# A change to a kernel

A Trainium2 kernel in raw Bass. Each change is traced through the code before it is run; then its result is given, and at the end why.

## The inputs

The reference program's inputs, by name, type and shape:

~~~text
x: float32 [4, 512, 512]
ctx_512: float32 [4, 512, 128]
L0_xattn_Wq: float32 [128, 128]
L0_xattn_Wk: float32 [128, 128]
L0_xattn_gamma_raw: float32 []
L0_ffn_router_w: float32 [8, 512]
L0_ffn_gate_w: float32 [8, 1024, 512]
L0_ffn_up_w: float32 [8, 1024, 512]
L0_ffn_down_w: float32 [8, 512, 1024]
~~~

## The kernel

This version passes the check below. Parts that the changes do not touch are left out, as marked.

~~~python
from contextlib import ExitStack
import concourse.bass as bass
from concourse import mybir
from concourse.alu_op_type import AluOpType as ALU
F32, BF16, I32, I8 = mybir.dt.float32, mybir.dt.bfloat16, mybir.dt.int32, mybir.dt.int8
ACT = mybir.ActivationFunctionType
AX = mybir.AxisListType
P = 128
EPS = 1e-5
MAGIC = 1.5 * 2.0 ** 23
LOWEST = -3.0e38
class Chain:
    def __init__(self, eng, sem):
        self.eng, self.sem, self.n = eng, sem, 0
# ... lines 15 to 17 left out
    def note(self, ins):
        ins.then_inc(self.sem, 1)
        self.n += 1
    def settle(self):
        self.eng.wait_ge(self.sem, self.n)
    def after(self, mark):
        self.eng.wait_ge(self.sem, mark)
# ... lines 25 to 28 left out
def build(nc, x, ctxT, wqT, wkT, gamma, routerT, gateT, upT, downT, out):
    B, N, H = x.shape
    D = wqT.shape[0]
    E = routerT.shape[-1]
    I = gateT.shape[-1]
    RT = N // P
    KH, KI = H // P, I // P
    T = B * N
    TT = T // P
    TOPK = 2
    KEEP = max(1, int(N * 0.3))
    ROUNDS = -(-KEEP // 8)
# ... lines 41 to 47 stand in the diff
    WLEN = KH * I
    NW = E * MATS
# ... lines 50 to 56 stand in the diff
    out_t = out.rearrange("b (t p) h -> (b t) p h", p=P)
    x1_t = x1d[:, :].rearrange("(t p) h -> t p h", p=P)
    weights_dram = tuple(w.rearrange("e p k n -> e p (k n)") for w in (gateT, upT, downT))
    ctx = ExitStack()
    with ctx:
        def sb(name, shape, dt=F32):
            return ctx.enter_context(nc.sbuf_tensor(name, shape, dt))
        def sem(name):
            return ctx.enter_context(nc.semaphore(name))
        bank = [ctx.enter_context(nc.psum_tensor(f"bank{i}", [P, 512], F32)) for i in range(8)]
        w8 = sb("w8", [P, NW, WLEN], I8)
        arena_w = sb("arena_w", [P, 2 * MATS * WLEN], BF16)
# ... lines 69 to 73 left out
        ones_f = sb("ones_f", [P, P])
# ... lines 75 to 81 left out
        abs_part = sb("abs_part", [P, NW])
        wmean = sb("wmean", [P, NW])
        wscale = sb("wscale", [P, NW])
        iota_i = sb("iota_i", [P, E + 1 + TILES], I32)
        iota_e = sb("iota_e", [P, E])
# ... lines 87 to 101 stand in the diff
        small = sb("small", [P, 8, TT])
        m_b = sb("m_b", [P, TT, E], BF16)
        st = sb("st", [P, 2, TT, 6])
# ... lines 105 to 109 left out
        b1 = sb("b1", [P, TT])
        a_ln2 = sb("a_ln2", [P, TT])
        b_ln2 = sb("b_ln2", [P, TT])
        now = sb("now", [P, 2, TT])
# ... lines 114 to 121 left out
        m8 = sb("m8", [P, RT, 8])
# ... lines 123 to 125 left out
        stage = [arena_w[:, 2 * s * WLEN:2 * (s + 1) * WLEN].bitcast(F32) for s in range(STAGES)]
        slot_w = arena_w[:, :]
        used = [0]
        def carve(n):
            o = used[0]
            used[0] += n
            assert used[0] <= ARENA, used[0]
            return arena[:, o:o + n]
        x_all = carve(TT * H).rearrange("p (t h) -> p t h", t=TT)
# ... lines 135 to 137 left out
        k_sb = [carve(N) for _ in range(2)]
        sig = carve(RT * N).rearrange("p (t n) -> p t n", t=RT)
        ctx_sb = [carve(N) for _ in range(2)]
        junk = [sig[:, t, :] for t in range(RT)]
        w_junk = arena[:, qk_at:qk_at + WLEN // 4].bitcast(I8)
        used[0] = scratch
        xq_f = carve(TT * ROW).rearrange("p (t h) -> p t h", t=TT)
        xq = xq_f.bitcast(BF16)
# ... lines 146 to 159 stand in the diff
        xT = carve(H // 2).bitcast(BF16).rearrange("p (k n) -> p k n", k=KH)
        relu_sb = [carve(512) for _ in range(2)]
        sq_sb = [carve(512) for _ in range(2)]
        act_sb = carve(I)
# ... lines 164 to 177 left out
        s_masks = sem("masks_made")
        s_pool_order = sem("pool_order")
        s_dve_order = sem("dve_order")
# ... lines 181 to 183 left out
        s_w_in = [sem(f"weights_in{s}") for s in range(STAGES)]
        s_gamma = sem("gamma_sigmoid")
# ... lines 186 to 189 left out
        s_sim_copied = sem("sim_copied")
        s_stats = sem("batch_statistics")
        s_searched = sem("thresholds_searched")
        s_flags = sem("flags_summed")
        s_slow = sem("slow_order")
# ... lines 195 to 200 stand in the diff
        s_ln2 = sem("ln2_coefs")
        s_h = sem("h_ready")
        s_h_max = sem("h_magnitudes")
        s_h_quant = sem("h_quantised")
        s_hT = sem("h_transposed")
        s_hT_copied = sem("h_transpose_copied")
        s_logits = sem("logits_ready")
# ... lines 208 to 212 left out
        s_scattered = sem("rows_scattered")
        s_abs = sem("abs_sums")
# ... lines 215 to 224 stand in the diff
        s_xr_in = [sem(f"routed_rows_in{s}") for s in range(2)]
        s_xt = sem("routed_transposed")
# ... lines 227 to 238 left out
        s_yb = [sem(f"second_rows_in{s}") for s in range(2)]
        s_x1r = [sem(f"x1_back{s}") for s in range(2)]
# ... lines 241 to 252 stand in the diff
        PAIRS = (LOOP_TO - LOOP_FROM) // 2
        @block.sync
        def _(sp):
            for s in s_y_stored:
                sp.sem_inc(s, 16)
            sp.dma_start(wq_sb[:, :], wqT).then_inc(s_const_in, 16)
# ... lines 259 to 269 stand in the diff
                sp.dma_start(ctx_sb[b % 2], ctxT[b]).then_inc(s_ctx_in[b % 2], 16)
                sp.dma_start(x_all[:, b * RT:(b + 1) * RT, :],
# ... lines 272 to 285 stand in the diff
            def step(i, par, store=True, load=True):
                if load:
                    sp.wait_ge(s_xt_copied, i + 1)
                    load_rows(i + 2, par)
# ... lines 290 to 303 left out
            for t in range(TT):
                if t >= 2:
                    sp.wait_ge(s_sum, t - 1)
                else:
                    for u in range(2):
                        sp.wait_ge(s_y_stored[u], 16 + 16 * ((TILES + 1 - u) // 2))
                sp.dma_start(x1r[t % 2], x1_t[t]).then_inc(s_x1r[t % 2], 16)
                if t >= 1:
                    sp.wait_ge(s_sum, t)
                    sp.dma_start(out_t[t - 1], o_sb[(t - 1) % 2]).then_inc(s_out, 16)
            sp.wait_ge(s_sum, TT)
            sp.dma_start(out_t[TT - 1], o_sb[(TT - 1) % 2]).then_inc(s_out, 16)
            sp.wait_ge(s_out, 16 * TT)
        @block.gpsimd
        def _(pool):
            order = Chain(pool, s_pool_order)
            for m in (ident_f, ident_b):
                order.note(pool.memset(m[:, :], 0.0))
# ... lines 322 to 327 stand in the diff
            order.settle()
            for m in (ident_f, ident_b):
                pool.affine_select(out=m[:, :], in_=m[:, :], compare_op=ALU.not_equal, fill=1.0, base=0,
                                   pattern=[[-1, P]], channel_multiplier=1).then_inc(s_masks, 1)
# ... lines 332 to 341 stand in the diff
                    pool.wait_ge(s_slot_free, e - 1)
                order.settle()
                if e:
                    pool.wait_ge(s_expanded, 16 * e)
# ... lines 346 to 377 stand in the diff
                if t >= 2:
                    pool.wait_ge(s_sum, t - 1)
# ... lines 380 to 396 stand in the diff
                    b = 2 * b2 + u
                    q_bank, k_bank = bank[2 * u], bank[2 * u + 1]
                    pe.wait_ge(s_ctx_in[u], 16 * b2 + 16)
                    nc.tensor.matmul(q_bank[:, :], wq_sb[:, :], ctx_sb[u], start=True, stop=True)
                    nc.tensor.matmul(k_bank[:, :], wk_sb[:, :], ctx_sb[u], start=True, stop=True).then_inc(s_qk, 1)
                    pe.wait_ge(s_qk_copied, 2 * b + 2)
                    for t in range(RT):
                        pe.wait_ge(s_sim_copied, RT * b + t + 1)
                        nc.tensor.matmul(bank[4 + t % 2][:, :], q_sb[u][:, t * P:(t + 1) * P], k_sb[u],
                                         start=True, stop=True).then_inc(s_sim, 1)
# ... lines 407 to 440 stand in the diff
                    u, into = t % 2, bank[2 + t % 2]
                    pe.wait_ge(s_h, RT * b + t + 1)
                    pe.wait_ge(s_hT_copied, RT * b + t + 1)
                    for k in range(KH):
                        last = nc.tensor.transpose(into[:, k * P:(k + 1) * P],
                                                   h_sb[half][:, t, k * P:(k + 1) * P], ident_f[:, :])
                    last.then_inc(s_hT, 1)
                    pe.wait_ge(s_hT_copied, 2 + RT * b + t + 1)
                    for k in range(KH):
                        last = nc.tensor.matmul(logit_bank[:, bass.ds((b * RT + t) * E, E)], hT[u][:, k, :],
                                                router_sb[:, k, :], start=(k == 0), stop=(k == KH - 1))
                    last.then_inc(s_logits, 1)
            pe.wait_ge(s_choice, 1)
            rows = TT * E
# ... lines 455 to 459 left out
                                 start=False, stop=(s == TT - 1))
            for t in range(TT):
# ... lines 462 to 472 stand in the diff
                for k in range(KH):
                    last = nc.tensor.transpose(xT_bank[:, k * P:(k + 1) * P], xr[par][:, k * P:(k + 1) * P],
                                               ident_b[:, :])
                last.then_inc(s_xt, 1)
            def gate_up(i):
                e = expert(i)
                at = (e & 1) * (MATS * WLEN)
                pe.wait_ge(s_expanded, e * 16 + 16)
                pe.wait_ge(s_xt_copied, i + 1)
                for hf in range(2):
                    if not (isinstance(i, int) and i == 0):
                        pe.wait_ge(s_act, 2 * i - 1 + hf)
                    for m in range(2):
                        for k in range(KH):
                            last = nc.tensor.matmul(
# ... lines 488 to 491 left out
            def act_T(i, par):
                pe.wait_ge(s_aq, i + 1)
                pe.wait_ge(s_at_copied, i)
                for k in range(KI):
                    last = nc.tensor.transpose(aT_bank[:, k * P:(k + 1) * P], aq[par][:, k * P:(k + 1) * P],
                                               ident_b[:, :])
                last.then_inc(s_at, 1)
            def down(i, par):
# ... lines 500 to 504 left out
                for k in range(KI):
                    last = nc.tensor.matmul(bank[6 + par][:, :], aT[par][:, k, :],
# ... lines 507 to 530 left out
        def _(act):
            for s in act_starts:
# ... lines 533 to 543 stand in the diff
                act.wait_ge(s_gamma, 1)
                nc.scalar.activation(w8[:, bass.ds(k, 1), :], stage[s], ACT.Copy,
                                     scale=wscale[:, bass.ds(k, 1)]).then_inc(s_w8[s], 1)
            with act.Fori(0, B // 2) as b2:
                for u in range(2):
                    b = 2 * b2 + u
                    act.wait_ge(s_qk, b + 1)
                    nc.scalar.copy(q_sb[u], bank[2 * u][:, :]).then_inc(s_qk_copied, 1)
                    nc.scalar.copy(k_sb[u], bank[2 * u + 1][:, :]).then_inc(s_qk_copied, 1)
                    for t in range(RT):
                        act.wait_ge(s_sim, RT * b + t + 1)
# ... lines 555 to 601 stand in the diff
                    nc.scalar.activation(relu_sb[hf], bank[2 * hf][:, :], ACT.Relu).then_inc(s_act_order, 1)
                    act.wait_ge(s_act_order, 2 * i + hf + 1)
# ... lines 604 to 606 left out
            def copy_T(i, par):
# ... lines 608 to 610 left out
                nc.scalar.copy(aT[par].rearrange("p k n -> p (k n)"), bank[5][:, :].bitcast(BF16)).then_inc(s_at_copied, 1)
            def scale_y(i, par):
                act.wait_ge(s_y, 1 + i + 1)
                act.wait_ge(s_osc, i + 1)
                act.wait_ge(s_y_stored[par], 16 + 8 * (i - par))
# ... lines 616 to 633 left out
        def _(dve):
            V = nc.vector
# ... lines 636 to 647 stand in the diff
            V.tensor_scalar(g_ident[:, :], ident_f[:, :], g_half[:, :], None, ALU.mult).then_inc(s_g_ident, 1)
            chain.note(V.memset(low[:, 1, :], LOW_END[1]))
            chain.note(V.memset(high[:, 1, :], HIGH_END[1]))
# ... lines 651 to 657 stand in the diff
                chain.note(V.tensor_tensor(total, even, odd, ALU.add))
                chain.note(V.tensor_tensor(gap, even, odd, ALU.subtract))
                chain(V.tensor_tensor(squares, st[:, g, :, 2], st[:, g, :, 5], ALU.add))
# ... lines 661 to 664 left out
            def inverse_roots(g):
# ... lines 666 to 671 left out
                chain(V.tensor_scalar(y.bitcast(I32), bits.bitcast(I32), -1.0, float(0x5F3759DF), ALU.mult, ALU.add))
                for r in range(3):
                    chain(V.tensor_tensor(t, y, y, ALU.mult))
# ... lines 675 to 687 stand in the diff
                V.tensor_scalar(row(w8, k), stage[s], wscale[:, bass.ds(k, 1)], 1.0,
                                ALU.mult, ALU.min).then_inc(s_w8[s], 1)
            chain.restart()
            with dve.Fori(0, B // 2) as b2:
                for u in range(2):
                    b = 2 * b2 + u
                    dve.wait_ge(s_x_in[u], 16 * b2 + 16)
# ... lines 695 to 697 left out
                    for t in range(RT):
                        dve.wait_ge(s_sim_copied, 2 + RT * b + t + 1)
# ... lines 700 to 756 left out
            with dve.If(any_bad > 0):
                with dve.Fori(0, TT) as i:
                    tile_bad = dve.value_load(flags_i[0:1, bass.ds(i, 1)], min_val=0, max_val=P)
                    with dve.If(tile_bad > 0):
                        slow(V.tensor_copy(below[0], row(sim, i)))
                        for n in range(ROUNDS):
                            slow(V.max(m8[:, 0, :], below[0]))
                            if n < ROUNDS - 1:
                                slow(V.match_replace(below[0], m8[:, 0, :], below[0], LOWEST))
                        c = (KEEP - 1) % 8
                        slow(V.tensor_copy(now[:, 0, bass.ds(i, 1)], m8[:, 0, c:c + 1]))
# ... lines 768 to 823 stand in the diff
                    b = 2 * b2 + u
                    for t in range(RT):
                        dve.wait_ge(s_h, RT * b + t + 1)
# ... lines 827 to 833 left out
                    marks = []
                    for t in range(RT):
                        dve.wait_ge(s_hT, RT * b + t + 1)
# ... lines 837 to 870 left out
            V.tensor_tensor(m_b[:, :, :], rt[:, 6, :, :], rt[:, 10, :, :], ALU.add).then_inc(s_choice, 1)
            chain(V.tensor_tensor(red[:, 7, :], red[:, 3, :], red[:, 4, :], ALU.add))
            chain(V.reciprocal(red[:, 2, :], red[:, 7, :]))
# ... lines 874 to 885 stand in the diff
            for c in range(TOPK):
# ... lines 887 to 932 stand in the diff
                V.tensor_scalar(fs[par], xr_f[par][:, H // 2:H // 2 + 1], expert_c[:, bass.ds(e, 1)], None,
                                ALU.mult).then_inc(s_dve_order, 1)
                V.tensor_copy(xT.rearrange("p k n -> p (k n)"), bank[4][:, 0:H // 2].bitcast(BF16)).then_inc(s_xt_copied, 1)
            def products(i):
                for hf in range(2):
                    dve.wait_ge(s_sq, 2 * i + hf + 1)
# ... lines 939 to 945 stand in the diff
                chain(V.tensor_scalar(top, top, fs[par], EPS, ALU.mult, ALU.max))
                chain(V.reciprocal(inv, top))
                chain(V.tensor_scalar(k, inv, fs[par], 127.0, ALU.mult, ALU.mult))
# ... lines 949 to 951 left out
                V.tensor_scalar(aq[par], act_r, MAGIC, 127.0, ALU.subtract, ALU.min).then_inc(s_aq, 1)
                if not (isinstance(i, int) and i < 2):
                    dve.wait_ge(s_y_copied, 2 + i - 1)
                V.tensor_scalar(osc[par], top, expert_d[:, bass.ds(e, 1)], None, ALU.mult).then_inc(s_osc, 1)
            def step(i, par, more=True):
# ... lines 957 to 982 left out
def kernel(**inputs):
# ... lines 984 to 990 left out
    E, I, H = gate.shape
# ... lines 992 to 1008 left out
    for name in _INS:
        arr = arrays[name]
        feed[name + "_in"] = arr
        args.append(nc.dram_tensor(name + "_in", arr.shape, mb.dt.from_np(arr.dtype), kind="ExternalInput").ap())
# ... lines 1013 to 1016 left out
~~~

## The check

Each version is built for the chip and then run in the instruction-level simulator with its race detector on. The run must end, and the outputs must be finite and agree with the reference within bounds. A version can fail by a data race, a semaphore race, a deadlock, NaN or inf, wrong values, a read of memory that it has not written, or a refusal by the build. The simulator fills memory that was never written with NaN and refuses most reads of bytes that still belong to an earlier tile.

## Change 1, to the kernel above

~~~diff
--- before.py
+++ after.py
@@ -41,7 +41,6 @@
     LOW_END, HIGH_END = (-0.4, 0.545 * N), (1.1, 0.146 * N)
     COUNTS = 6
     TARGET = KEEP - 4.5
-    REGION = T + P
     TILES = T * TOPK // P + E - 1
     ROW = H // 2 + 1
     MATS = 3
@@ -50,7 +49,7 @@
     STAGES = 3
     ARENA = 13328
     SIM_SCALE = 1.0 / (float((D // 4) ** 0.5) * 4)
-    xs = nc.dram_tensor("routed_rows", [E * REGION, ROW], F32)
+    xs = nc.dram_tensor("routed_rows", [TILES * P, ROW], F32)
     ys = nc.dram_tensor("expert_rows", [TILES * P, H], F32)
     x1d = nc.dram_tensor("x1_rows", [T, H], F32)
     x_t = x.rearrange("b (t p) h -> (b t) p h", p=P)
@@ -87,15 +86,14 @@
         iota_p = sb("iota_p", [P, 1])
         iota_t = sb("iota_t", [P, TILES])
         g_ident = sb("g_ident", [P, P])
-        next_row = sb("next_row", [P, E])
+        first_row = sb("first_row", [P, E])
         slots = sb("slots", [P, TT, TOPK], I32)
-        slots_f = sb("slots_f", [P, 3, TT * TOPK])
-        y_slots = sb("y_slots", [P, TT, TOPK], I32)
         combine = sb("combine", [P, TT, TOPK])
-        pad_slots = sb("pad_slots", [P, E], I32)
-        tab = sb("tab", [P, 4, TILES])
-        tab_i = sb("tab_i", [P, 2, TILES], I32)
-        ends = sb("ends", [P, 4, E])
+        zero_rows = sb("zero_rows", [P, ROW])
+        tab = sb("tab", [P, TILES])
+        past = sb("past", [P, TILES, E - 1])
+        tab_i = sb("tab_i", [P, TILES], I32)
+        ends = sb("ends", [P, 3, E])
         ends_i = sb("ends_i", [P, 2, E], I32)
         expert_c = sb("expert_c", [P, E])
         expert_d = sb("expert_d", [P, E])
@@ -146,14 +144,13 @@
         hT = [carve(H).rearrange("p (k n) -> p k n", k=KH) for _ in range(2)]
         used[0] = 0
         rt = carve(14 * TT * E).rearrange("p (n t e) -> p n t e", n=14, t=TT)
-        zero_rows = carve(ROW)
-        h_sb = [arena_w[:, :].bitcast(F32)[:, (MATS * WLEN) // 2 + u * RT * H:(MATS * WLEN) // 2 + (u + 1) * RT * H]
+        h_sb = [w8[:, NW - 4 + 2 * u:NW - 2 + 2 * u, :].rearrange("p k w -> p (k w)").bitcast(F32)
                 .rearrange("p (t h) -> p t h", t=RT) for u in range(2)]
         SIM_MATS = TT * N * 4 // WLEN
         sim = w8[:, NW - SIM_MATS:NW, :].rearrange("p k w -> p (k w)").bitcast(F32).rearrange(
             "p (t n) -> p t n", t=TT)
-        below = [ctx_sb[0], ctx_sb[1], k_sb[0], k_sb[1]]
-        diag = below[0].rearrange("p (t n) -> p t n", t=RT)
+        below = ctx_sb
+        diag = k_sb[0].rearrange("p (t n) -> p t n", t=RT)
         used[0] = 0
         xr_f = [carve(ROW) for _ in range(2)]
         xr = [v.bitcast(BF16) for v in xr_f]
@@ -195,6 +192,7 @@
         s_sig = sem("sigmoids_ready")
         s_adj = sem("adjacency_ready")
         s_diag = sem("row_scales_ready")
+        s_diag_used = sem("row_scales_used")
         s_x1p = sem("x1_summed")
         s_x1 = sem("x1_ready")
         s_x1_stored = sem("x1_stored")
@@ -215,10 +213,9 @@
         s_wsum = sem("weight_sums")
         s_wscale = sem("weight_scales")
         s_w8 = [sem(f"weights_rounded{s}") for s in range(STAGES)]
+        s_zeroed = sem("routed_rows_zeroed")
         s_tables = sem("tile_tables")
         s_xq_free = sem("quantised_rows_left")
-        s_y_slots = sem("expert_row_places")
-        s_padded = sem("regions_padded")
         s_slot_free = sem("weight_slot_free")
         s_clipped = sem("weights_clipped")
         s_expanded = sem("experts_expanded")
@@ -241,12 +238,18 @@
         s_sum = sem("token_sums")
         s_out = sem("out_stored")
         dve_starts = [s_stats, s_wscale, s_h_quant, s_h_quant]
-        act_starts = [s_abs, s_sim_copied, s_sim_copied, s_x1, s_x1, s_hT_copied,
+        act_starts = [s_abs, s_sim_copied, s_sim_copied] + RT * [s_x1] + [s_hT_copied,
                       s_hT_copied, s_y_copied, s_y_copied]
         pe_starts = [s_wsum, s_logits, s_logits, s_y]
         W_SEARCH, W_ADJ = STAGES, STAGES + STAGES * (COUNTS // 2)
-        assert W_ADJ + STAGES * B == NW
-        POOL_CLIPS = [k for k in range(NW) if k < W_ADJ or k % STAGES == 0]
+        W_REST = W_ADJ + 2 * B
+        assert W_REST == NW - 4
+        passing = [(k, k % STAGES) for k in range(W_ADJ)] + [(W_ADJ, 0), (W_ADJ + 1, 1), (W_REST, 2)] + \
+                  [(k, (k - W_ADJ) % 2) for k in range(W_ADJ + 2, W_REST)] + \
+                  [(W_REST + 1, 0), (W_REST + 2, 1), (W_REST + 3, 2)]
+        ADJ_TURN = W_ADJ // STAGES
+        LAST_TURN = [sum(1 for _k, s in passing if s == u) for u in range(STAGES)]
+        POOL_CLIPS = list(range(W_ADJ)) + list(range(W_ADJ, W_REST, 2))
         block = ctx.enter_context(nc.Block())
         LOOP_FROM, LOOP_TO = 2, TILES - 1
         assert (LOOP_TO - LOOP_FROM) % 2 == 0
@@ -259,11 +262,13 @@
             sp.dma_start(wk_sb[:, :], wkT).then_inc(s_const_in, 16)
             sp.dma_start(router_sb[:, :, :], routerT).then_inc(s_const_in, 16)
             sp.dma_start(g_raw[:, :], gamma.to_broadcast([P, 1])).then_inc(s_const_in, 16)
-            def load_weights(k):
+            def load_weights(n):
+                k, s = passing[n]
                 e, m = divmod(k, MATS)
-                if k >= STAGES:
-                    sp.wait_ge(s_w8[k % STAGES], k // STAGES)
-                sp.dma_start(stage[k % STAGES], weights_dram[m][e]).then_inc(s_w_in[k % STAGES], 16)
+                turn = sum(1 for _k, u in passing[:n] if u == s)
+                if turn:
+                    sp.wait_ge(s_w8[s], turn)
+                sp.dma_start(stage[s], weights_dram[m][e]).then_inc(s_w_in[s], 16)
             for b in range(B):
                 if b >= 2:
                     sp.wait_ge(s_stats, 1 + b - 1)
@@ -272,14 +277,16 @@
                              x_t[b * RT:(b + 1) * RT].rearrange("t p h -> p t h")).then_inc(s_x_in[b % 2], 16)
                 if 1 <= b <= STAGES:
                     load_weights(b - 1)
-            for k in range(STAGES, NW):
-                load_weights(k)
+                if b == 1:
+                    sp.wait_ge(s_masks, 9)
+                    sp.dma_start(xs[:, :].rearrange("(t p) r -> p t r", p=P),
+                                 zero_rows[:, :].unsqueeze(1).to_broadcast([P, TILES, ROW])).then_inc(s_zeroed, 16)
+            for n in range(STAGES, NW):
+                load_weights(n)
             sp.wait_ge(s_tables, 1)
             sp.wait_ge(s_scattered, 16 * TT * TOPK)
-            sp.wait_ge(s_padded, 16 * E)
             def load_rows(i, par):
-                row = sp.value_load(tab_i[0:1, 1, bass.ds(i, 1)], min_val=0, max_val=E * REGION - P)
-                sp.dma_start(xr_f[par], xs[bass.ds(row, P), :]).then_inc(s_xr_in[par], 16)
+                sp.dma_start(xr_f[par], xs[bass.ds(i * P, P), :]).then_inc(s_xr_in[par], 16)
             def store_rows(i, par):
                 sp.wait_ge(s_y_copied, 2 + i + 1)
                 sp.dma_start(ys[bass.ds(i * P, P), :], y_sb[par]).then_inc(s_y_stored[par], 16)
@@ -322,6 +329,7 @@
             order.note(pool.memset(tri_b[:, :], 1.0))
             pool.memset(ones_b[:, :], 1.0).then_inc(s_masks, 1)
             pool.memset(ones_f[:, :], 1.0).then_inc(s_masks, 1)
+            pool.memset(zero_rows[:, :], 0.0).then_inc(s_masks, 1)
             pool.iota(iota_i[:, 0:E], pattern=[[1, E]], base=0, channel_multiplier=0).then_inc(s_masks, 1)
             pool.iota(iota_i[:, E:E + 1], pattern=[[1, 1]], base=0, channel_multiplier=1).then_inc(s_masks, 1)
             pool.iota(iota_i[:, E + 1:E + 1 + TILES], pattern=[[1, TILES]], base=0, channel_multiplier=0).then_inc(s_masks, 1)
@@ -332,10 +340,13 @@
             pool.affine_select(out=tri_b[:, :], in_=tri_b[:, :], compare_op=ALU.is_gt, fill=0.0, base=0,
                                pattern=[[1, P]], channel_multiplier=-1).then_inc(s_masks, 1)
             def clip(k):
-                pool.wait_ge(s_w8[k % STAGES], k // STAGES + 1)
+                n, s = next((n, s) for n, (m, s) in enumerate(passing) if m == k)
+                pool.wait_ge(s_w8[s], 1 + sum(1 for _k, u in passing[:n] if u == s))
                 order.note(pool.tensor_scalar(w8[:, k, :], w8[:, k, :], 1.0, -1.0, ALU.min, ALU.max))
             def expand(e):
                 if e >= 2:
+                    if e == 2:
+                        pool.wait_ge(s_tables, 1)
                     end = pool.value_load(ends_i[0:1, 0, e - 2:e - 1], min_val=0, max_val=TILES)
                     pool.wait_ge(s_y, 1 + end)
                     pool.sem_inc(s_slot_free, 1)
@@ -346,32 +357,23 @@
                 o = (e % 2) * MATS * WLEN
                 pool.dma_start(slot_w[:, o:o + MATS * WLEN].rearrange("p (m w) -> p m w", m=MATS),
                                w8[:, e * MATS:(e + 1) * MATS, :]).then_inc(s_expanded, 16)
-            EARLY = 11
-            for k in POOL_CLIPS[:EARLY]:
+            for k in POOL_CLIPS:
                 clip(k)
-            pool.wait_ge(s_clipped, B)
-            expand(0)
             pool.wait_ge(s_slots, 1)
-            order.note(pool.memset(zero_rows, 0.0))
-            order.settle()
+            pool.wait_ge(s_zeroed, 16)
             for t in range(TT):
                 for c in range(TOPK):
                     pool.indirect_dma_start(
                         xs[:, :], bass.IndirectOffsetOnAxis(ap=slots[:, t, c:c + 1], axis=0),
                         xq_f[:, t, :], None).then_inc(s_scattered, 16)
-            pool.wait_ge(s_tables, 1)
-            for e in range(E):
-                pool.indirect_dma_start(
-                    xs[:, :], bass.IndirectOffsetOnAxis(ap=pad_slots[:, e:e + 1], axis=0),
-                    zero_rows, None).then_inc(s_padded, 16)
-            late = list(POOL_CLIPS[EARLY:])
+                if t == TT // 2:
+                    for u in range(2):
+                        pool.wait_ge(s_w8[u], LAST_TURN[u])
+                    expand(0)
+            pool.wait_ge(s_w8[2], LAST_TURN[2])
+            pool.wait_ge(s_clipped, B + 1)
             for e in range(1, E):
-                while late and late[0] < (e + 1) * MATS:
-                    clip(late.pop(0))
                 expand(e)
-                if late:
-                    clip(late.pop(0))
-            pool.wait_ge(s_y_slots, 1)
             for u in range(2):
                 pool.wait_ge(s_y_stored[u], 16 + 16 * ((TILES + 1 - u) // 2))
             for t in range(TT):
@@ -380,17 +382,17 @@
                 for c, (buf, sm) in enumerate(((ya, s_ya), (yb, s_yb))):
                     pool.indirect_dma_start(
                         buf[t % 2], None, ys[:, :],
-                        bass.IndirectOffsetOnAxis(ap=y_slots[:, t, c:c + 1], axis=0)).then_inc(sm[t % 2], 16)
+                        bass.IndirectOffsetOnAxis(ap=slots[:, t, c:c + 1], axis=0)).then_inc(sm[t % 2], 16)
         @block.tensor
         def _(pe):
             for s in pe_starts:
                 pe.sem_inc(s, 1)
             pe.wait_ge(s_const_in, 64)
-            pe.wait_ge(s_masks, 8)
+            pe.wait_ge(s_masks, 9)
             logit_bank, rank_bank = bank[0], bank[1]
-            def weight_sum(k):
-                pe.wait_ge(s_abs, 1 + k + 1)
-                nc.tensor.matmul(bank[7][:, 0:1], ones_f[:, :], abs_part[:, bass.ds(k, 1)],
+            def weight_sum(k, sums, col=0):
+                pe.wait_ge(s_abs, 1 + sums)
+                nc.tensor.matmul(bank[7][:, col:col + 1], ones_f[:, :], abs_part[:, bass.ds(k, 1)],
                                  start=True, stop=True).then_inc(s_wsum, 1)
             with pe.Fori(0, B // 2) as b2:
                 for u in range(2):
@@ -407,34 +409,38 @@
             for k in range(STAGES):
                 if k:
                     pe.wait_ge(s_wscale, 1 + k)
-                weight_sum(k)
+                weight_sum(k, k + 1)
             with pe.Fori(0, COUNTS // 2) as j:
                 for m in range(STAGES):
                     pe.wait_ge(s_wscale, 1 + W_SEARCH + STAGES * j + m)
-                    weight_sum(W_SEARCH + STAGES * j + m)
+                    weight_sum(W_SEARCH + STAGES * j + m, W_SEARCH + STAGES * j + m + 1)
             pe.wait_ge(s_searched, 1)
             nc.tensor.matmul(bank[6][:, 0:TT], ones_f[:, :], bad[:, :], start=True, stop=True).then_inc(s_flags, 1)
             pe.wait_ge(s_g_ident, 1)
-            with pe.Fori(0, B) as b:
+            def x1_sums(b, first=False):
+                pe.wait_ge(s_wscale, 1 + W_ADJ + 2 * b)
                 for m in range(2):
-                    pe.wait_ge(s_wscale, 1 + W_ADJ + STAGES * b + m)
-                    weight_sum(W_ADJ + STAGES * b + m)
+                    weight_sum(W_ADJ + 2 * b + m, W_ADJ + 2 * b + m + (1 if first else 2), m)
                 pe.wait_ge(s_diag, b + 1)
+                for i in range(RT):
+                    pe.wait_ge(s_x1, RT * b + i + 1)
+                    last = nc.tensor.matmul(bank[2 + i][:, :], diag[:, i, :], x_all[:, bass.ds(b * RT + i, 1), :],
+                                            start=True, stop=False)
+                last.then_inc(s_diag_used, 1)
                 pe.wait_ge(s_adj, RT * b + RT)
                 for i in range(RT):
-                    into = bank[4 + i % 2]
-                    pe.wait_ge(s_x1, RT * b + i + 1)
-                    nc.tensor.matmul(into[:, :], diag[:, i, :], x_all[:, bass.ds(b * RT + i, 1), :],
-                                     start=True, stop=False)
-                    nc.tensor.matmul(into[:, :], g_ident[:, :], sig[:, i, :],
-                                     start=False, stop=False)
+                    into = bank[2 + i]
+                    nc.tensor.matmul(into[:, :], g_ident[:, :], sig[:, i, :], start=False, stop=False)
                     for j in range(RT):
-                        last = nc.tensor.matmul(into[:, j * P:(j + 1) * P],
-                                                sig[:, j, i * P:(i + 1) * P],
+                        last = nc.tensor.matmul(into[:, j * P:(j + 1) * P], sig[:, j, i * P:(i + 1) * P],
                                                 g_ident[:, :], start=False, stop=(j == RT - 1))
                     last.then_inc(s_x1p, 1)
-                pe.wait_ge(s_wscale, 1 + W_ADJ + STAGES * b + 2)
-                weight_sum(W_ADJ + STAGES * b + 2)
+            x1_sums(0, first=True)
+            with pe.Fori(1, B) as b:
+                x1_sums(b)
+            pe.wait_ge(s_wscale, 1 + W_REST)
+            for m in range(3):
+                weight_sum(W_REST + m, W_REST + m + 1, m)
             with pe.Fori(0, B // 2) as b2:
                 for b_t in range(2 * RT):
                     b, t, half = 2 * b2 + b_t // RT, b_t % RT, b_t // RT
@@ -462,11 +468,12 @@
                 last = nc.tensor.matmul(rank_bank[:, rows:rows + E], ones_b[:, :], m_b[:, t, :],
                                         start=(t == 0), stop=(t == TT - 1))
             last.then_inc(s_rank, 1)
+            weight_sum(NW - 1, NW)
             xT_bank = bank[4][:, 0:H // 2].bitcast(BF16)
             aT_bank = bank[5][:, :].bitcast(BF16)
             pe.wait_ge(s_tables, 1)
             def expert(i):
-                return pe.value_load(tab_i[0:1, 0, bass.ds(i, 1)], min_val=0, max_val=E - 1)
+                return pe.value_load(tab_i[0:1, bass.ds(i, 1)], min_val=0, max_val=E - 1)
             def rows_T(i, par):
                 pe.wait_ge(s_xr_in[par], 16 * (i // 2) + 16 if isinstance(i, int) else i * 8 + 16 - 8 * par)
                 pe.wait_ge(s_xt_copied, i)
@@ -533,11 +540,11 @@
                 act.sem_inc(s, 1)
             act.wait_ge(s_const_in, 64)
             nc.scalar.activation(g_sig[:, :], g_raw[:, :], ACT.Sigmoid).then_inc(s_gamma, 1)
-            def magnitude(k, s, turn):
+            def magnitude(k, s, turn, sums=None, into=w_junk):
                 act.wait_ge(s_w_in[s], 16 * turn + 16)
-                act.wait_ge(s_abs, k + 1)
+                act.wait_ge(s_abs, k + 1 if sums is None else sums)
                 act.wait_ge(s_gamma, 1)
-                nc.scalar.activation(w_junk, stage[s], ACT.Abs,
+                nc.scalar.activation(into, stage[s], ACT.Abs,
                                      accum_out=abs_part[:, bass.ds(k, 1)]).then_inc(s_abs, 1)
             def rounded(k, s):
                 act.wait_ge(s_wscale, 1 + k + 1)
@@ -555,47 +562,62 @@
                         act.wait_ge(s_gamma, 1)
                         nc.scalar.mul(sim[:, bass.ds(RT * b + t, 1), :], bank[4 + t % 2][:, :],
                                       SIM_SCALE).then_inc(s_sim_copied, 1)
-            def three(k, turn, rounds, between=lambda: None):
+            def three(k, turn):
                 magnitude(k, 0, turn)
                 magnitude(k + 1, 1, turn)
                 rounded(k, 0)
                 magnitude(k + 2, 2, turn)
-                between()
-                if rounds > 1:
-                    rounded(k + 1, 1)
-            three(0, 0, 2)
+                rounded(k + 1, 1)
+            three(0, 0)
             with act.Fori(0, COUNTS // 2) as j:
-                three(W_SEARCH + STAGES * j, 1 + j, 2)
-            with act.Fori(0, B) as b:
-                act.wait_ge(s_searched, 2)
+                three(W_SEARCH + STAGES * j, 1 + j)
+            act.wait_ge(s_searched, 2)
+            def x1_out(b):
+                for t in range(RT):
+                    act.wait_ge(s_x1p, RT * b + t + 1)
+                    act.wait_ge(s_gamma, 1)
+                    nc.scalar.activation(x_all[:, bass.ds(RT * b + t, 1), :], bank[2 + t][:, :], ACT.Identity,
+                                         bias=b1[:, bass.ds(RT * b + t, 1)]).then_inc(s_x1, 1)
+                act.wait_ge(s_x1, RT + RT * b + RT)
+                act.dma_start(x1d[bass.ds(b * N, N), :].rearrange("(t p) h -> p t h", p=P),
+                              x_all[:, bass.ds(RT * b, RT), :]).then_inc(s_x1_stored, 16)
+            def batch(b, first=False):
+                k = W_ADJ + 2 * b
+                for m in range(2):
+                    magnitude(k + m, m, ADJ_TURN + b, k + m + 1 if first else k + m + 2)
+                if not first:
+                    x1_out(b - 1)
                 for t in range(RT):
                     nc.scalar.activation(sig[:, t, :], sim[:, bass.ds(RT * b + t, 1), :], ACT.Sigmoid).then_inc(s_sig, 1)
-                def x1_out():
-                    for t in range(RT):
-                        act.wait_ge(s_x1p, RT * b + t + 1)
-                        act.wait_ge(s_gamma, 1)
-                        nc.scalar.activation(x_all[:, bass.ds(RT * b + t, 1), :], bank[4 + t % 2][:, :], ACT.Identity,
-                                             bias=b1[:, bass.ds(RT * b + t, 1)]).then_inc(s_x1, 1)
-                    act.wait_ge(s_x1, 2 + RT * b + RT)
-                    act.dma_start(x1d[bass.ds(b * N, N), :].rearrange("(t p) h -> p t h", p=P),
-                                  x_all[:, bass.ds(RT * b, RT), :]).then_inc(s_x1_stored, 16)
-                three(W_ADJ + STAGES * b, 1 + COUNTS // 2 + b, 1, between=x1_out)
+                if first:
+                    magnitude(W_REST, 2, ADJ_TURN, k + 3)
+                rounded(k, 0)
+            batch(0, first=True)
+            with act.Fori(1, B) as b:
+                batch(b)
+            x1_out(B - 1)
+            for m in (1, 2):
+                magnitude(W_REST + m, m - 1, ADJ_TURN + B)
             act.wait_ge(s_ln2, 1)
             with act.Fori(0, B // 2) as b2:
-              for u in range(2):
-                b = 2 * b2 + u
-                act.wait_ge(s_h_quant, b + 1)
-                act.wait_ge(s_gamma, 1)
-                for t in range(RT):
-                    at = bass.ds(RT * b + t, 1)
-                    nc.scalar.activation(h_sb[u][:, t, :], x_all[:, at, :], ACT.Identity, bias=b_ln2[:, at],
-                                         scale=a_ln2[:, at]).then_inc(s_h, 1)
-                for t in range(RT):
-                    act.wait_ge(s_hT, RT * b + t + 1)
-                    act.wait_ge(s_logits, RT * b + t + 1)
-                    nc.scalar.copy(hT[t % 2].rearrange("p k n -> p (k n)"), bank[2 + t % 2][:, :]).then_inc(s_hT_copied, 1)
+                for u in range(2):
+                    b = 2 * b2 + u
+                    act.wait_ge(s_h_quant, b + 1)
+                    act.wait_ge(s_gamma, 1)
+                    for t in range(RT):
+                        at = bass.ds(RT * b + t, 1)
+                        nc.scalar.activation(h_sb[u][:, t, :], x_all[:, at, :], ACT.Identity, bias=b_ln2[:, at],
+                                             scale=a_ln2[:, at]).then_inc(s_h, 1)
+                    for t in range(RT):
+                        act.wait_ge(s_hT, RT * b + t + 1)
+                        act.wait_ge(s_logits, RT * b + t + 1)
+                        nc.scalar.copy(hT[t % 2].rearrange("p k n -> p (k n)"), bank[2 + t % 2][:, :]).then_inc(s_hT_copied, 1)
             act.wait_ge(s_rmax, 1)
             nc.scalar.activation(rt[:, 2, :, :], rt[:, 1, :, :], ACT.Exp).then_inc(s_exp, 1)
+            for m, s in ((1, 0), (2, 1), (0, 2)):
+                rounded(W_REST + m, s)
+            magnitude(NW - 1, 2, LAST_TURN[2] - 1, into=w8[:, NW - 1, :])
+            rounded(NW - 1, 2)
             def squares(i):
                 for hf in range(2):
                     act.wait_ge(s_gu, 2 * i + hf + 1)
@@ -636,12 +658,11 @@
             chain = Chain(dve, s_dve_order)
             for s in dve_starts:
                 dve.sem_inc(s, 1)
-            dve.wait_ge(s_masks, 8)
+            dve.wait_ge(s_masks, 9)
             chain.note(V.tensor_copy(iota_e[:, :], iota_i[:, 0:E]))
             chain.note(V.tensor_copy(iota_p[:, :], iota_i[:, E:E + 1]))
             chain.note(V.tensor_copy(iota_t[:, :], iota_i[:, E + 1:E + 1 + TILES]))
             chain.settle()
-            chain.note(V.tensor_scalar(next_row[:, :], iota_e[:, :], float(REGION), None, ALU.mult))
             dve.wait_ge(s_gamma, 1)
             chain.note(V.tensor_scalar(g_half[:, :], g_sig[:, :], 0.5, None, ALU.mult))
             chain(V.tensor_scalar(g_rest[:, :], g_sig[:, :], -1.0, 1.0, ALU.mult, ALU.add))
@@ -651,7 +672,7 @@
             def row(tiles, i):
                 return tiles[:, bass.ds(i, 1), :].rearrange("p a n -> p (a n)")
             def apart():
-                dve.wait_ge(s_masks, 8)
+                dve.wait_ge(s_masks, 9)
             def mean_var(g):
                 even, odd = st[:, g, :, 1], st[:, g, :, 4]
                 total, gap, squares, gap2 = (nw[:, n, g, :] for n in range(4))
@@ -675,13 +696,13 @@
                     chain(V.tensor_tensor(t, t, v, ALU.mult))
                     chain(V.tensor_scalar(t, t, -0.5, 1.5, ALU.mult, ALU.add))
                     chain(V.tensor_tensor(rstd[:, g, :] if r == 2 else y, y, t, ALU.mult))
-            def weight_scale(k):
+            def weight_scale(k, column=0, sums=None):
                 col = bass.ds(k, 1)
-                dve.wait_ge(s_wsum, 1 + k + 1)
+                dve.wait_ge(s_wsum, 1 + (k + 1 if sums is None else sums))
                 apart()
-                chain(V.tensor_scalar(wmean[:, col], bank[7][:, 0:1], 1.0 / (P * WLEN), EPS, ALU.mult, ALU.max))
-                ins = V.reciprocal(wscale[:, col], wmean[:, col])
-                ins.then_inc(s_wscale, 1)
+                chain(V.tensor_scalar(wmean[:, col], bank[7][:, column:column + 1], 1.0 / (P * WLEN), EPS,
+                                      ALU.mult, ALU.max))
+                V.reciprocal(wscale[:, col], wmean[:, col]).then_inc(s_wscale, 1)
             def rounded(k, s):
                 dve.wait_ge(s_wscale, 1 + k + 1)
                 apart()
@@ -768,56 +789,68 @@
                         slow(V.tensor_scalar(place[:, bass.ds(i, 1)], m8[:, 0, c:c + 1], 0.0, None, ALU.mult))
                         slow.restart()
             V.engine_nop().then_inc(s_searched, 1)
-            with dve.Fori(0, B) as b:
-                marks = []
+            def clip(k):
+                chain(V.tensor_scalar(row(w8, k), row(w8, k), 1.0, -1.0, ALU.min, ALU.max))
+            def x1_stats(b):
                 for t in range(RT):
-                    chain.note(V.tensor_scalar(below[t], row(sim, RT * b + t), now[:, 0, bass.ds(RT * b + t, 1)], LOWEST,
-                                               ALU.is_gt, ALU.mult))
-                    marks.append(chain.n)
-                for t in range(RT):
-                    chain.after(marks[t])
-                    chain.note(V.tensor_tensor(below[t], below[t], row(sim, RT * b + t), ALU.add))
-                    marks[t] = chain.n
-                for t in range(RT):
-                    chain.after(marks[t])
-                    chain.note(V.max(m8[:, t, :], below[t]))
+                    dve.wait_ge(s_x1, RT + RT * b + t + 1)
+                    apart()
+                    chain.note(V.bn_stats(row(st[:, 0], RT * b + t), row(x_all, RT * b + t)))
+            def batch(b, first=False):
                 chain.note(V.tensor_tensor(pick[:, 0], iota_e[:, :].unsqueeze(1).to_broadcast([P, RT, 8]),
                                            place[:, bass.ds(RT * b, RT)].unsqueeze(2).to_broadcast([P, RT, 8]),
                                            ALU.is_equal))
-                chain.settle()
+                for half in range(2):
+                    marks = []
+                    for t in (2 * half, 2 * half + 1):
+                        chain.note(V.tensor_scalar(below[t % 2], row(sim, RT * b + t),
+                                                   now[:, 0, bass.ds(RT * b + t, 1)], LOWEST, ALU.is_gt, ALU.mult))
+                        marks.append(chain.n)
+                    for t in (2 * half, 2 * half + 1):
+                        chain.after(marks[t % 2])
+                        chain.note(V.tensor_tensor(below[t % 2], below[t % 2], row(sim, RT * b + t), ALU.add))
+                        marks[t % 2] = chain.n
+                    for t in (2 * half, 2 * half + 1):
+                        chain.after(marks[t % 2])
+                        chain.note(V.max(m8[:, t, :], below[t % 2]))
+                    chain.settle()
                 chain.note(V.tensor_tensor(pick[:, 1], pick[:, 0], m8[:, :, :], ALU.mult))
+                if not first:
+                    dve.wait_ge(s_diag_used, b)
+                    apart()
                 for t in range(RT):
                     chain.note(V.tensor_scalar(diag[:, t, :], ident_f[:, :], a1[:, bass.ds(RT * b + t, 1)], None, ALU.mult))
                 chain.settle()
+                V.engine_nop().then_inc(s_diag, 1)
                 chain(V.tensor_reduce(thr[:, :], pick[:, 1], AX.X, ALU.add))
-                V.engine_nop().then_inc(s_diag, 1)
                 for t in range(RT):
                     dve.wait_ge(s_sig, RT * b + t + 1)
                     apart()
                     V.scalar_tensor_tensor(sig[:, t, :], row(sim, RT * b + t), thr[:, t:t + 1], sig[:, t, :],
                                            ALU.is_ge, ALU.mult).then_inc(s_adj, 1)
-                k = W_ADJ + STAGES * b
-                weight_scale(k)
-                weight_scale(k + 1)
-                dve.wait_ge(s_x1p, RT * b + RT)
+                k = W_ADJ + 2 * b
+                weight_scale(k, 0, k + 2)
+                weight_scale(k + 1, 1)
                 rounded(k + 1, 1)
-                for t in range(RT):
-                    dve.wait_ge(s_x1, 2 + RT * b + t + 1)
-                    apart()
-                    chain.note(V.bn_stats(row(st[:, 0], RT * b + t), row(x_all, RT * b + t)))
-                weight_scale(k + 2)
-                rounded(k + 2, 2)
-                for m in (1, 2):
-                    dve.wait_ge(s_w8[m], 1 + COUNTS // 2 + b + 1)
-                    apart()
-                    chain(V.tensor_scalar(row(w8, k + m), row(w8, k + m), -1.0, None, ALU.max))
+                if not first:
+                    x1_stats(b - 1)
+                dve.wait_ge(s_w8[1], ADJ_TURN + b + 1)
+                apart()
+                clip(k + 1)
                 V.engine_nop().then_inc(s_clipped, 1)
                 chain.restart()
+            batch(0, first=True)
+            with dve.Fori(1, B) as b:
+                batch(b)
+            x1_stats(B - 1)
+            chain.settle()
             mean_var(slice(0, 1))
             inverse_roots(slice(0, 1))
             chain.note(V.tensor_copy(a_ln2[:, :], rstd[:, 0, :]))
             chain(V.scalar_tensor_tensor(b_ln2[:, :], mean[:, 0, :], -1.0, rstd[:, 0, :], ALU.mult, ALU.mult))
             V.engine_nop().then_inc(s_ln2, 1)
+            for m in range(3):
+                weight_scale(W_REST + m, m, W_REST + 3)
             chain.restart()
             with dve.Fori(0, B // 2) as b2:
                 for u in range(2):
@@ -874,12 +907,26 @@
             for c in range(TOPK):
                 chain.note(V.tensor_tensor(combine[:, :, c], red[:, 3 + c, :], red[:, 2, :], ALU.mult))
             dve.wait_ge(s_rank, 1)
-            chain.note(V.tensor_tensor(rt[:, 11, :, :], bank[1][:, 0:TT * E].rearrange("p (t e) -> p t e", e=E),
-                                       next_row[:, :].unsqueeze(1).to_broadcast([P, TT, E]), ALU.add))
+            rows, tiles, end = bank[1][:, TT * E:TT * E + E], ends[:, 0, :], ends[:, 2, :]
+            chain(V.tensor_scalar(ends_i[:, 1, :], rows, float(P - 1), None, ALU.add))
+            chain(V.tensor_scalar(ends_i[:, 0, :], ends_i[:, 1, :], 7, None, ALU.arith_shift_right))
+            chain(V.tensor_copy(tiles, ends_i[:, 0, :]))
+            chain.note(V.tensor_copy(ends[:, 1, :], tiles))
+            chain.note(V.tensor_copy(ends[:, 2, :], tiles))
             chain.settle()
+            src, dst = 1, 2
+            for step in (1, 2, 4):
+                chain.note(V.tensor_copy(ends[:, dst, 0:step], ends[:, src, 0:step]))
+                chain(V.tensor_tensor(ends[:, dst, step:E], ends[:, src, step:E], ends[:, src, 0:E - step], ALU.add))
+                src, dst = dst, src
+            end = ends[:, src, :]
+            chain(V.tensor_tensor(first_row[:, :], end, tiles, ALU.subtract))
+            chain(V.tensor_scalar(first_row[:, :], first_row[:, :], float(P), None, ALU.mult))
+            chain(V.tensor_tensor(rt[:, 11, :, :], bank[1][:, 0:TT * E].rearrange("p (t e) -> p t e", e=E),
+                                  first_row[:, :].unsqueeze(1).to_broadcast([P, TT, E]), ALU.add))
             for c in range(TOPK):
                 chain.note(V.tensor_tensor(rt[:, 12 + c, :, :], rt[:, 11, :, :], rt[:, 6 + 4 * c, :, :], ALU.mult))
-            chain(V.tensor_tensor(next_row[:, :], bank[1][:, TT * E:TT * E + E], next_row[:, :], ALU.add))
+            chain.settle()
             for c in range(TOPK):
                 chain.note(V.tensor_reduce(red[:, c, :], rt[:, 12 + c, :, :], AX.X, ALU.add))
             chain.settle()
@@ -887,46 +934,24 @@
                 chain.note(V.tensor_copy(slots[:, :, c], red[:, c, :]))
             chain.settle()
             V.engine_nop().then_inc(s_slots, 1)
-            rows, tiles, end = ends[:, 0, :], ends[:, 1, :], ends[:, 2, :]
-            chain(V.tensor_scalar(ends[:, 3, :], iota_e[:, :], -float(REGION), None, ALU.mult))
-            chain(V.tensor_tensor(rows, next_row[:, :], ends[:, 3, :], ALU.add))
-            chain(V.tensor_scalar(ends_i[:, 1, :], rows, float(P - 1), None, ALU.add))
-            chain(V.tensor_scalar(ends_i[:, 0, :], ends_i[:, 1, :], 7, None, ALU.arith_shift_right))
-            chain(V.tensor_copy(tiles, ends_i[:, 0, :]))
-            chain(V.tensor_copy(end[:, 0:1], tiles[:, 0:1]))
-            for e in range(1, E):
-                chain(V.tensor_tensor(end[:, e:e + 1], end[:, e - 1:e], tiles[:, e:e + 1], ALU.add))
-            chain(V.tensor_copy(ends_i[:, 0, :], end))
-            chain(V.tensor_scalar(small[:, 0, 0:1], end[:, E - 1:E], -1.0, None, ALU.add))
-            chain(V.tensor_scalar(tab[:, 0, :], iota_t[:, :], small[:, 0, 0:1], None, ALU.min))
-            chain(V.memset(tab[:, 1, :], 0.0))
-            chain(V.tensor_scalar(tab[:, 2, :], tab[:, 0, :], float(P), None, ALU.mult))
-            chain(V.tensor_scalar(ends[:, 3, :], tiles, -float(P), float(REGION), ALU.mult, ALU.add))
-            for e in range(E - 1):
-                chain(V.tensor_scalar(tab[:, 3, :], tab[:, 0, :], end[:, e:e + 1], None, ALU.is_ge))
-                chain(V.tensor_tensor(tab[:, 1, :], tab[:, 1, :], tab[:, 3, :], ALU.add))
-                chain(V.scalar_tensor_tensor(tab[:, 2, :], tab[:, 3, :], ends[:, 3, e:e + 1], tab[:, 2, :],
-                                             ALU.mult, ALU.add))
-            chain(V.tensor_copy(tab_i[:, 0, :], tab[:, 1, :]))
-            chain(V.tensor_copy(tab_i[:, 1, :], tab[:, 2, :]))
-            chain(V.tensor_scalar(ends[:, 3, :], next_row[:, :], iota_p[:, :], None, ALU.add))
-            chain(V.tensor_copy(pad_slots[:, :], ends[:, 3, :]))
+            chain.note(V.tensor_copy(ends_i[:, 0, :], end))
+            chain(V.tensor_tensor(past[:, :, :], iota_t[:, :].unsqueeze(2).to_broadcast([P, TILES, E - 1]),
+                                  end[:, 0:E - 1].unsqueeze(1).to_broadcast([P, TILES, E - 1]), ALU.is_ge))
+            chain(V.tensor_reduce(tab[:, :], past[:, :, :], AX.X, ALU.add))
+            chain(V.tensor_copy(tab_i[:, :], tab[:, :]))
             V.engine_nop().then_inc(s_tables, 1)
-            row_f, past, less = slots_f[:, 0, :], slots_f[:, 1, :], slots_f[:, 2, :]
-            chain(V.tensor_copy(row_f, slots[:, :, :].rearrange("p t c -> p (t c)")))
-            chain(V.tensor_scalar(ends[:, 3, :], tiles, float(P), -float(REGION), ALU.mult, ALU.add))
-            chain(V.tensor_copy(less, row_f))
-            for e in range(E - 1):
-                chain(V.tensor_scalar(past, row_f, float((e + 1) * REGION), None, ALU.is_ge))
-                chain(V.scalar_tensor_tensor(less, past, ends[:, 3, e:e + 1], less, ALU.mult, ALU.add))
-            V.tensor_copy(y_slots[:, :, :].rearrange("p t c -> p (t c)"), less).then_inc(s_y_slots, 1)
+            weight_scale(NW - 1)
+            for k, s in ((W_REST + 1, 0), (W_REST + 2, 1), (W_REST, 2), (NW - 1, 2)):
+                dve.wait_ge(s_w8[s], LAST_TURN[s] - (1 if k == W_REST else 0))
+                clip(k)
+            V.engine_nop().then_inc(s_clipped, 1)
             dve.wait_ge(s_wscale, 1 + NW)
             wm = wmean[:, :].rearrange("p (e m) -> p m e", m=MATS)
             chain(V.tensor_tensor(expert_c[:, :], wm[:, 0, :], wm[:, 0, :], ALU.mult))
             chain(V.tensor_tensor(expert_c[:, :], expert_c[:, :], wm[:, 1, :], ALU.mult))
             chain(V.tensor_scalar(expert_d[:, :], wm[:, 2, :], 1.0 / 127.0, None, ALU.mult))
             def rows_in(i, par):
-                e = dve.value_load(tab_i[0:1, 0, bass.ds(i, 1)], min_val=0, max_val=E - 1)
+                e = dve.value_load(tab_i[0:1, bass.ds(i, 1)], min_val=0, max_val=E - 1)
                 dve.wait_ge(s_xt, i + 1)
                 if not (isinstance(i, int) and i == 0):
                     dve.wait_ge(s_gu, 2 * i)
@@ -939,7 +964,7 @@
                     V.tensor_tensor(act_sb[:, hf * 512:(hf + 1) * 512], bank[2 * hf + 1][:, :], sq_sb[hf],
                                     ALU.mult).then_inc(s_act, 1)
             def quantise(i, par):
-                e = dve.value_load(tab_i[0:1, 0, bass.ds(i, 1)], min_val=0, max_val=E - 1)
+                e = dve.value_load(tab_i[0:1, bass.ds(i, 1)], min_val=0, max_val=E - 1)
                 top, inv, k = tiny[:, 0:1], tiny[:, 1:2], tiny[:, 2:3]
                 dve.wait_ge(s_act, 2 * i + 2)
                 chain(V.tensor_reduce(top, act_sb, AX.X, ALU.max, apply_absolute_value=True))
~~~

### Trace

1. Hunks in order.
   - `REGION` goes and `xs` shrinks to `[TILES * P, ROW]`.
   - `first_row`, `zero_rows`, `past` and a smaller `tab`, `tab_i`, `ends` replace `next_row`, `slots_f`, `y_slots`, `pad_slots`.
   - `h_sb` moves to w8 matrices NW-4 to NW-1, `below` shrinks to `ctx_sb`, and `diag` is `k_sb[0]`.
   - Semaphores `s_diag_used` and `s_zeroed` are new. `s_x1` starts at RT. `passing`, `ADJ_TURN` and `LAST_TURN` are new, and `POOL_CLIPS` is redefined.
   - SP follows `passing`, zeroes `xs`, and reads rows at `i * P`.
   - Pool clips, scatters and expands in a new order.
   - PE gets `x1_sums` on banks 2 to 5 and two or three columns of bank 7.
   - ACT gets `batch` and `x1_out`, plus four late roundings.
   - DVE gets a two-half `batch`, a prefix scan, tables by comparison, and late clips.

2. Sizes. The old assertion `W_ADJ + STAGES * B == NW` with W_ADJ = 3 + 9 = 12 and E = 8 gives NW = 24, B = 4. The new W_REST = 12 + 8 = 20 = NW - 4, so the assertion holds. The arena sum (x_all 8192, q and k 2048, sig 2048, ctx 1024) fits 13328 with N = H = 512, RT = 4, TT = 16, I = 1024 and WLEN = 4096. TILES = 32 + 7 = 39. New SBUF is 1028 B (`zero_rows`) plus 1092 B (`past`), less about 1200 B removed; growth is under 1 KiB and the total cannot be formed.

3. `passing`: k 0..11 on k % 3; then (12,0), (13,1), (20,2); 14..19 alternating 0 and 1; (21,0), (22,1), (23,2). That is 24 entries. LAST_TURN = [9, 9, 6]. Do ACT's turns match the loads? Matrix 20 is the fifth load of stage 2: ADJ_TURN = 4 waits 80. Matrices 21 and 22 are ninth: turn 8 waits 144. Matrix 23 is sixth: turn 5 waits 96. All match.

4. Does the out-of-order matrix 20 upset `s_abs`? ACT order is 0..11, 12, 13, 20, 14..19, 21, 22, 23, with one initial count. Magnitude 12 waits 13, 13 waits 14, 20 waits k + 3 = 15, 14 waits 16, 19 waits 21, and 21 waits 22. Each equals the count before it. PE for 12 waits 14, for 14 waits 17 (1 + 16), and for 20 waits 22. Fifteen magnitudes precede 14, so 17 means 14 is done. Correct.

5. Bank 7 with two columns: can DVE read column 0 while PE writes column 1? `weight_scale(k, 0, k + 2)` waits `s_wsum` 1 + k + 2, which is both sums. The next pair begins after `s_wscale` 1 + 12 + 2b, which is both scales. The three final sums are read only after 1 + 23. The second `start=True` clears bits, not data, as the Trainium skill's PSUM page says, so column 0 stays. Matrix 23's sum follows `s_choice`, after DVE's earlier reads.

6. Banks 2 to 5: batch 0, i = 0..3 waits `s_x1` 1..4, met by the RT initial counts. Batch 1 waits 5..8, which are `x1_out(0)`'s evacuations. Batch 3 waits 13..16. The first matmul of each bank has start=True and no other group opens there, so the partial sums held over `s_adj` survive. Before batch 0 the sims in banks 4 and 5 were copied ahead of `s_searched`. The transposes into banks 2 and 3 wait on `s_h`, which follows the last `x1_out`.

7. Is there a cycle between ACT, PE and DVE? ACT batch 1 does magnitudes 14 and 15, then `x1_out(0)`, which needs `s_x1p`, which needs only `s_adj` of batch 0. Batch 1 sigmoids follow; DVE's adjacency 1 waits for them; PE's diag part needs `s_diag` = 2 and `s_x1`. ACT's `rounded(14, 0)` comes last and needs DVE's scale after adjacency. DVE's `x1_stats(0)` waits 5..8, given by `x1_out(0)` before the sigmoids. No cycle. The last batch is closed by `x1_out(3)` and `x1_stats(3)`, up to 20 = 4 + 16.

8. Reuse in the batch. `diag` is rewritten in batch b after `s_diag_used` b, counted after PE's last diag matmul of b - 1. `sig` is rewritten after `x1_out(b-1)` has waited all four `s_x1p`. Each half of `below` ends in `chain.settle()`. `w_junk` spans 1024 floats at `qk_at`; lines 135 to 137 are left out, but the old `below` already used k_sb beside these magnitudes.

9. Sim overlap: sim holds matrices 16..23, two per batch. Batch 2 writes 16 and 17 (sim of batch 0); batch 3 writes 18 and 19 (batch 1). Those rows were finished before adjacency 2's scale. `h_sb` on 20..23 is written after `s_ln2`, when all sim is dead. ACT writes 20..23 again after `s_rmax`, which follows the logits and so PE's reads of h. DVE's last h reads come before it too, though lines 837 to 870 that settle them are left out. Magnitude 23 writes `w8[:, NW - 1, :]`, int8 [P, 4096], instead of `w_junk`, which xq then occupies. Magnitudes 21 and 22 precede ACT's `s_ln2` wait, so they precede xq.

10. Stages against slots: slot 0 covers stage 0 and half of stage 1. `expand(0)` waits both at 9, met by ACT's rounding of 21 and 22, which depend on no scatter. Slot 1 waits `s_w8[2]` 6 and `s_clipped` 5 (four batches plus one). Load 23 waits `s_w8[2]` 5, that is rounding of 20; DVE's scale 23 precedes ACT's rounding 23, and DVE's clips wait after it. No cycle. Clips: Pool has 0..11, 12, 14, 16, 18; DVE has 13, 15, 17, 19 and 20..23. All 24 are covered. Increments of `s_w8[1]` by ACT, DVE and ACT again are separated by the reload's wait.

11. Zeroing: `s_masks` gets 5 + 1 + 2 + 1 = 9 increments, and every wait is 9. The DMA writes 128 × 39 runs of 1028 B, each destination once, far below 65,535 per engine. Only the source repeats. Pool waits `s_zeroed` 16 before scattering, and SP waits `s_scattered` before reading. The DMA page requires exactly such completion waits.

12. Scan: steps 1, 2, 4 ping-pong planes 1 and 2, finishing in plane 2 with inclusive sums; plane 0 keeps tiles. `first_row` = (end - tiles) × 128. Every step settles. The rank addition has one PSUM input. Largest slot is below 39 × 128. `past` compares tile number with seven ends, giving 0..7; unused tiles get expert 7 and zero rows, with `top` held at EPS. Gathers use `slots`, matching ys rows `i * P`. Pool reads `ends_i` after `s_tables` at e = 2, after it holds `end`.

13. Remaining hazard: `xr_f` lands over `rt`. The last `rt` read is before `s_slots`, and SP waits for `s_tables`. Closed.

14. Weighing: no fault was found. The riskiest new access is the reuse of w8 matrices 20..23 for sim, then h, then weights; `act.wait_ge(s_rmax, 1)` before the late `rounded` calls closes it, with unseen DVE settling the remaining doubt. SBUF space is a smaller doubt. The forecast is a pass.

Verdict before the run: it passes the check (chance of passing: 80 in 100).

### Result

The version passed the check.

## Why change 1 passed

A near version failed with a data race:

~~~text
PsumBankConflict: PSUM bank conflict (core 0): DVE READ(bank7) and the earlier PE WRITE(bank7) both use PSUM bank 7, partitions 0-31, and nothing orders them: the earlier instruction is PE instruction #39 and engine DVE is only synchronized with PE instructions through #38.
Prior Instruction I-754 :  PE Matmult wait:S[abs_sums]>=15 out=[dt.float32@bank7_set+1:[[512, 128], [1, 1]]] in=[dt.float32@abs_part_set+13:[[24, 128], [1, 1]], dt.float32@ones_f_set:[[128, 128], [1, 128]]] start_tensor_calc=True stop_tensor_calc=True tile_size=(128, 128) tile_position=(0, 0)  update:S[weight_sums]++1
[cut]
~~~

From that version to this one:

~~~diff
--- before.py
+++ after.py
@@ -697,7 +697,7 @@
                     chain(V.tensor_scalar(t, t, -0.5, 1.5, ALU.mult, ALU.add))
                     chain(V.tensor_tensor(rstd[:, g, :] if r == 2 else y, y, t, ALU.mult))
-            def weight_scale(k, column=0):
+            def weight_scale(k, column=0, sums=None):
                 col = bass.ds(k, 1)
-                dve.wait_ge(s_wsum, 1 + k + 1)
+                dve.wait_ge(s_wsum, 1 + (k + 1 if sums is None else sums))
                 apart()
                 chain(V.tensor_scalar(wmean[:, col], bank[7][:, column:column + 1], 1.0 / (P * WLEN), EPS,
@@ -830,5 +830,5 @@
                                            ALU.is_ge, ALU.mult).then_inc(s_adj, 1)
                 k = W_ADJ + 2 * b
-                weight_scale(k, 0)
+                weight_scale(k, 0, k + 2)
                 weight_scale(k + 1, 1)
                 rounded(k + 1, 1)
@@ -851,5 +851,5 @@
             V.engine_nop().then_inc(s_ln2, 1)
             for m in range(3):
-                weight_scale(W_REST + m, m)
+                weight_scale(W_REST + m, m, W_REST + 3)
             chain.restart()
             with dve.Fori(0, B // 2) as b2:
~~~

The place most exposed is PSUM bank 7, which now holds two weight sums at once. In `x1_sums`, PE issues `weight_sum(..., m)` for columns 0 and 1 with no wait on DVE between them. DVE may therefore read column 0 only once both matmuls are done, and `weight_scale(k, 0, k + 2)` makes it so. For k = 12 it waits until `s_wsum` reaches 15, one initial count plus 14 sums.

The near version waited for `1 + k + 1` = 14. Its message names the DVE read of bank 7 against the PE matmul on `abs_part_set+13`, writing `bank7_set+1`, with DVE synchronized only through PE #38. That is matrix 13 in column 1, so the reader is the scale of matrix 12.

The three late sums have the same shape. `weight_scale(W_REST + m, m, W_REST + 3)` waits for 24. The message does not show that pair, but the code does.

In the other direction, `pe.wait_ge(s_wscale, 1 + W_ADJ + 2 * b)` holds the next pair back until both scales are done.

The deciding rule is the PSUM page's: guard by bank and quadrant, not by address. The message enforces the same rule. Disjoint columns do not help. The page measured such PE-write and VectorE-read collisions on trn2 as error 1004. This kernel was not run on a chip.

The trace in hindsight. The forecast was right. Step 5 decided it: it asked whether DVE can read column 0 while PE writes column 1, and closed it with the wait of `1 + k + 2`, 15 for matrix 12. Recounted: `LAST_TURN` = [9, 9, 6], the `s_abs` waits 14, 17 and 22, nine mask increments, 1200 B removed, and `x1_stats` up to 20 all hold. Steps 8 and 9 leaned on left-out lines for `qk_at` and for DVE's reads of h; the pass settles those doubts for the simulator only. Step 14 named the w8 reuse as the riskiest access, while the near version broke in bank 7.

To carry over. When a change puts several small matmul results in different columns of one PSUM bank with no wait between them, check that the first reader waits for the last of those writes, not only for its own column, and that the next group waits for all the reads.
